# A change to a kernel

A Trainium2 kernel in raw Bass. Each change is traced through the code before it is run; then its result is given, and at the end why.

## The inputs

From the reference program:

~~~python
kernel_name = 'mk_vit_tower_d1_tok_img256_r4_a9f777'
~~~

The reference program's inputs, by name, type and shape:

~~~text
x: float32 [16, 1, 128, 512]
L0_tok_W: float32 [64, 64]
L0_tok_b: float32 [64]
L0_tok_pos_embed: float32 [1, 1024, 64]
L0_attn_kln_weight: float32 [8, 1, 8]
L0_attn_kln_bias: float32 [8, 1, 8]
L0_attn_vln_weight: float32 [8, 1, 8]
L0_attn_vln_bias: float32 [8, 1, 8]
L0_ffn_gate_w: float32 [64, 16]
L0_ffn_gate_b: float32 [16]
L0_ffn_w1: float32 [16, 64, 128]
L0_ffn_b1: float32 [16, 128]
L0_ffn_w2: float32 [16, 128, 64]
L0_ffn_b2: float32 [16, 64]
L0_ffn_gamma: float32 [64]
L0_ffn_beta: float32 [64]
~~~

## The kernel

This version passes the check below. Parts that the changes do not touch are left out, as marked.

~~~python
from contextlib import ExitStack
import concourse.bass as bass
from concourse import mybir
F32 = mybir.dt.float32
U32 = mybir.dt.uint32
ALU = mybir.AluOpType
ACT = mybir.ActivationFunctionType
AX_X = mybir.AxisListType.X
P = 128
B = 16
N = 1024
T = N // P
C = 64
# ... lines 14 to 17 left out
FH = 128
UN = P // NE
CHUNKS = FH // UN
W = 512
TILES = N // W
TT = W // P
STEP = CHUNKS * TILES
BANKS = 7
GRING = STEP
RRING = 4
EPS = 1e-5
TURN = 8
# ... lines 30 to 36 stand in the diff
    return g // TURN * len(POOL_SLOTS) + sum(x <= g % TURN for x in POOL_SLOTS)
def dve_gated(g):
    return g + 1 - pool_gated(g)
def has(batch):
    return 0 <= batch < B
def tower(nc, patches, tok_w, pos, vectors, kv_weight, kv_bias, per_row, w1, w2, b2, fixed, gates_turned,
          tokens_mem, x_mem, y_mem, embed_mem, out):
    with ExitStack() as ctx:
        def sb(name, shape, dt=F32):
            return ctx.enter_context(nc.sbuf_tensor(name, shape, dt))
        def sem(name):
            return ctx.enter_context(nc.semaphore(name))
        fixed_sb = sb("fixed_sb", [P, 2 * P + NE + T + 1])
        eye = fixed_sb[:, 0:P]
# ... lines 51 to 66 left out
        b1s = sb("b1s", [P, CHUNKS])
        w1f = sb("w1f", [P, CHUNKS * P])
        w2f = sb("w2f", [P, CHUNKS * C])
        nw2m = sb("nw2m", [P, CHUNKS])
        w2s = sb("w2s", [P, CHUNKS * C])
# ... lines 72 to 79 stand in the diff
        b2x = sb("b2x", [P, C])
        b2y = sb("b2y", [P, C])
        one8 = sb("one8", [P, T])
        epsc = sb("epsc", [P, 1])
        warm = sb("warm", [P, 1])
        xin = [sb(f"xin{i}", [P, W]) for i in range(2)]
# ... lines 86 to 98 left out
        den = sb("den", [P, GROUPS])
        rden = sb("rden", [P, GROUPS])
# ... lines 101 to 106 stand in the diff
        x32 = sb("x32", [P, T * C])
        y32 = sb("y32", [P, W])
        f = sb("f", [P, T * C])
# ... lines 110 to 112 left out
        am = sb("am", [P, 2 * C])
# ... lines 114 to 123 left out
        xs = [sb(f"xs{i}", [P, W]) for i in range(2)]
# ... lines 125 to 141 left out
        rl = [sb(f"rl{i}", [P, W]) for i in range(RRING)]
        hg = [sb(f"hg{i}", [P, W]) for i in range(GRING)]
        yt = sb("yt", [P, W])
# ... lines 145 to 159 left out
        ps = [ctx.enter_context(nc.psum_tensor(f"ps{i}", [P, W], F32)) for i in range(BANKS)]
        py = ctx.enter_context(nc.psum_tensor("py", [P, W], F32))
        pos_in, embed_in, ffn_in = sem("pos_in"), sem("embed_in"), sem("ffn_in")
# ... lines 163 to 170 stand in the diff
        embedded, h_ready, sums_ready, hmean_ready, mean1_ready = (
            sem(x) for x in ("embedded", "h_ready", "sums_ready", "hmean_ready", "mean1_ready"))
        sum1_ready, hc_ready, sq1_ready, hss_ready, sqt_ready, ss1_ready, std1_ready, hstd_ready = (
            sem(x) for x in ("sum1_ready", "hc_ready", "sq1_ready", "hss_ready", "sqt_ready",
                             "ss1_ready", "std1_ready", "hstd_ready"))
        rstd1_ready, den_ready, rden_ready, n_ready, hcen_ready = (
            sem(x) for x in ("rstd1_ready", "den_ready", "rden_ready", "n_ready", "hcen_ready"))
        ht_turned, ht_copied = sem("ht_turned"), sem("ht_copied")
        m_done, m_copied, t_done, t_copied, kv_done, am0_ready, am_ready = (
            sem(x) for x in ("m_done", "m_copied", "t_done", "t_copied", "kv_done", "am0_ready",
                             "am_ready"))
        attended, osc_ready, h2_ready, halves_ready, stats_ready = (
            sem(x) for x in ("attended", "osc_ready", "h2_ready", "halves_ready", "stats_ready"))
        std2_ready, nmean2_ready, rstd2_ready, shift2_ready, xn_ready, hb_ready = (
            sem(x) for x in ("std2_ready", "nmean2_ready", "rstd2_ready", "shift2_ready", "xn_ready",
                             "hb_ready"))
        x_turned, xs_ready = sem("x_turned"), sem("xs_ready")
        biased_ready = sem("biased_ready")
        logits_done, logit_ready, top_ready, topi_ready, topf_ready, gap_ready, egap_ready = (
            sem(x) for x in ("logits_done", "logit_ready", "top_ready", "topi_ready", "topf_ready",
                             "gap_ready", "egap_ready"))
        gden_ready, wt1_ready, wt2_ready, hits_ready, gats_ready, gates_ready = (
            sem(x) for x in ("gden_ready", "wt1_ready", "wt2_ready", "hits_ready", "gats_ready",
                             "gates_ready"))
        spread_ready = sem("spread_ready")
        g_turned, g_copied = sem("g_turned"), sem("g_copied")
        gates32_ready, gates_out, gates_in = (sem(x) for x in ("gates32_ready", "gates_out", "gates_in"))
        s_done, relu_done = sem("s_done"), sem("relu_done")
        gated_dve, gated_pool = sem("gated_dve"), sem("gated_pool")
        y_pairs = sem("y_pairs")
        x0_ready = sem("x0_ready")
        e32_ready, e_out, e_in = sem("e32_ready"), sem("e_out"), sem("e_in")
        ht32_ready, x32_ready, y32_ready = (sem(x) for x in ("ht32_ready", "x32_ready", "y32_ready"))
        ht_out, x_out, y_out, ht_in, x_in, f_in = (
            sem(x) for x in ("ht_out", "x_out", "y_out", "ht_in", "x_in", "f_in"))
        yc_ready, ss3_ready, std3_ready = (sem(x) for x in ("yc_ready", "ss3_ready", "std3_ready"))
        rstd3_ready, yn_ready, yg_ready, res_ready = (
            sem(x) for x in ("rstd3_ready", "yn_ready", "yg_ready", "res_ready"))
        y_half, end_copied, end_turned, end_y_ready, end_sq_ready, end_ss_ready = (
            sem(x) for x in ("y_half", "end_copied", "end_turned", "end_y_ready", "end_sq_ready", "end_ss_ready"))
        end_std_ready, end_rstd_ready, end_yg_ready, end_res_ready = (
            sem(x) for x in ("end_std_ready", "end_rstd_ready", "end_yg_ready", "end_res_ready"))
# ... lines 213 to 216 left out
        def wait(eng, s, value):
            if value > 0:
                eng.wait_ge(s, value)
# ... lines 220 to 244 left out
        def _(sp):
# ... lines 246 to 257 left out
            def gates_from_memory(k, par):
                sp.wait_ge(gates_out, 16 * k)
                wait(sp, y_pairs, CHUNKS * (k - 1))
# ... lines 261 to 272 left out
            def tokens_from_memory(k):
                sp.wait_ge(ht_out, P // 32 * 16 * (k - 2))
                sp.wait_ge(attended, k)
                sp.dma_start(ht[:, :], tokens_mem[:, :]).then_inc(ht_in, 16)
# ... lines 277 to 313 left out
            sp.dma_start(b1s[:, :], per_row[:, NE:NE + CHUNKS]).then_inc(b1_in, 16)
# ... lines 315 to 352 left out
        def _(pool):
# ... lines 354 to 360 left out
            def center_tokens(k):
# ... lines 362 to 367 left out
                nc.gpsimd.tensor_tensor(blocks(hcen), blocks(h[k % 3]), per_block(nmean1),
                                        ALU.add).then_inc(hcen_ready, 1)
            def add_attention(k):
# ... lines 371 to 373 left out
                nc.gpsimd.tensor_tensor(h2[:, :], osc[:, :], h[k % 3][:, :], ALU.add).then_inc(h2_ready, 1)
# ... lines 375 to 378 left out
            def gate_sum(k):
                pool.wait_ge(egap_ready, k + 1)
                wait(pool, wt1_ready, k)
                nc.gpsimd.tensor_tensor(gden[:, :], egap[:, :], one8[:, :], ALU.add).then_inc(gden_ready, 1)
            def experts(buf):
                return buf[:, :].rearrange("p (t e) -> p t e", e=NE)
            def weigh_experts(k):
                pool.wait_ge(wt1_ready, k + 1)
                pool.wait_ge(hits_ready, k + 1)
                if k == 1:
                    pool.wait_ge(spread_ready, 2)
# ... lines 390 to 398 left out
                if k > 0:
                    nc.gpsimd.tensor_tensor(gates[:, :], gat1[:, :], gat2[:, :], ALU.add).then_inc(gates_ready, 1)
# ... lines 401 to 406 left out
            def add_beta(k):
                pool.wait_ge(h2_ready, k + 1)
                wait(pool, res_ready, k - 3)
                nc.gpsimd.tensor_tensor(blocks(hb[k % 4]), blocks(h2), over_blocks(bet),
                                        ALU.add).then_inc(hb_ready, 1)
# ... lines 412 to 416 left out
            def add_residual(k):
                pool.wait_ge(yg_ready, k + 1)
                wait(pool, stored, 16 * k)
                nc.gpsimd.tensor_tensor(res[:, :], yg[:, :], hb[k % 4][:, :], ALU.add).then_inc(res_ready, 1)
            def gate_chunk(s, par, q):
                g = STEP * s + q
                n = pool_gated(g)
                pool.wait_ge(relu_done, n)
                wait(pool, y_pairs, (g - GRING) // 2 + 1)
                if s == 0:
                    pool.wait_ge(g_copied, 2)
                else:
                    pool.wait_ge(gates_in, UN * 16 * s)
                nc.gpsimd.tensor_tensor(pairs(hg[g % GRING]), pairs(rl[n % RRING]), gates_of(par, q % TILES),
                                        ALU.mult).then_inc(gated_pool, 1)
            def bias_products():
                pool.wait_ge(w2_in, 16)
                pool.wait_ge(b1_in, 16)
                nc.gpsimd.tensor_tensor(wb[:, :].rearrange("p (n c) -> p n c", c=C),
# ... lines 436 to 471 stand in the diff
                if s == 0:
                    add_beta(1)
                if has(s + 2):
                    add_attention(s + 2)
                if has(s + 1):
                    exp_gap(s + 1)
                    gate_sum(s + 1)
# ... lines 479 to 486 stand in the diff
                    times_gamma(s - 1)
                    add_residual(s - 1)
# ... lines 489 to 492 left out
        def _(act):
# ... lines 494 to 498 left out
            def square_heads(k):
                act.wait_ge(hc_ready, k + 1)
# ... lines 501 to 506 left out
            def roots(k):
                act.wait_ge(ss1_ready, k + 1)
                wait(act, rstd1_ready, k)
                wait(act, den_ready, k)
                nc.scalar.activation(std1[:, :], ss1[:, :], ACT.Sqrt, bias=epsc[:, 0:1],
                                     scale=1.0 / C).then_inc(std1_ready, 1)
                act.wait_ge(hss_ready, k + 1)
                nc.scalar.activation(hstd[:, :], hss[:, :], ACT.Sqrt,
# ... lines 515 to 522 stand in the diff
            def copy_t(k):
                act.wait_ge(t_done, k + 1)
                nc.scalar.activation(tm[:, :], ps[5][0:C + 1, 0:C], ACT.Copy).then_inc(t_copied, 1)
            def root_again(k):
                act.wait_ge(stats_ready, k + 1)
                wait(act, rstd2_ready, k)
                wait(act, shift2_ready, k)
                nc.scalar.activation(std2[:, :], stats2[:, :, 1], ACT.Sqrt,
                                     bias=epsc[:, 0:1]).then_inc(std2_ready, 1)
                nc.scalar.activation(nmean2[:, :], stats2[:, :, 0], ACT.Copy,
                                     scale=-1.0).then_inc(nmean2_ready, 1)
# ... lines 534 to 541 left out
                    last = nc.scalar.activation(xn[k % 3][:, block_of(t)], h2[:, block_of(t)], ACT.Identity,
                                                bias=shift2[:, t:t + 1], scale=rstd2[:, t:t + 1])
                last.then_inc(xn_ready, 1)
# ... lines 545 to 550 stand in the diff
                nc.scalar.activation(gates_of(par, half), pairs(ps[3 + half]), ACT.Copy).then_inc(g_copied, 1)
            def add_gate_bias_rows(k):
                act.wait_ge(logits_done, k + 1)
                nc.scalar.activation(ps[4][:, P:2 * P], ps[4][:, 0:P], ACT.Identity,
# ... lines 555 to 566 left out
            def scale_last(k):
                act.wait_ge(rstd3_ready, k + 1)
                wait(act, yg_ready, k)
                for t in range(T):
                    last = nc.scalar.activation(yn[:, block_of(t)], yc[:, block_of(t)], ACT.Copy,
                                                scale=rstd3[:, t:t + 1])
                last.then_inc(yn_ready, 1)
            def relu(s, q):
                g = STEP * s + q
                n = pool_gated(g)
                c = q // TILES
                act.wait_ge(s_done, g + 1)
                wait(act, gated_pool, n - RRING)
                nc.scalar.activation(rl[n % RRING][:, :], ps[bank_of(g)][:, :], ACT.Relu,
                                     bias=b1s[:, c:c + 1]).then_inc(relu_done, 1)
            def negate_b1():
                act.wait_ge(b1_in, 16)
                nc.scalar.activation(nb1[:, :], b1s[:, :], ACT.Copy, scale=-1.0).then_inc(nb1_ready, 1)
            def out_weight_means(first, last_c):
                if first == 0:
                    act.wait_ge(w2_in, 16)
                for c in range(first, last_c):
                    last = nc.scalar.activation(w2s[:, block_of(c)], w2f[:, block_of(c)], ACT.Copy, scale=-1.0 / C,
# ... lines 590 to 596 stand in the diff
                last.then_inc(centred, 1)
            square_heads(0)
            square_tokens(0)
            roots(0)
            copy_ht(0)
            negate_b1()
            out_weight_means(0, CHUNKS // 2)
            copy_m(0)
# ... lines 605 to 632 stand in the diff
                                root_again(1)
                            if pool_gated(q) == NORMALISE_AFTER:
                                normalise_again(1)
                if s == 0:
                    copy_x(1, 1, bank=1)
# ... lines 638 to 646 left out
                if has(s + 2):
                    root_again(s + 2)
                if has(s + 3):
                    roots(s + 3)
                if has(s + 2):
                    normalise_again(s + 2)
                if has(s + 3):
                    copy_m(s + 3)
                if has(s + 3):
                    copy_t(s + 3)
            pipeline(step)
            for half in range(2):
                act.wait_ge(y_half, half + 1)
                nc.scalar.activation(yt[:, half_of(half)], (py, ps[2])[half][:, 0:W // 2],
                                     ACT.Copy).then_inc(end_copied, 1)
# ... lines 662 to 668 left out
        def _(dve):
            dve.wait_ge(pos_in, 2 * 16)
            nc.vector.tensor_tensor(blocks(posb), blocks(posb), over_blocks(tokb),
                                    ALU.add).then_inc(pos_ready, 1)
# ... lines 673 to 680 left out
            def add_position(k, bank=6):
                dve.wait_ge(embedded, k + 1)
                wait(dve, h2_ready, k - 2)
                nc.vector.tensor_tensor(h[k % 3][:, :], ps[bank][:, :], posb[:, :], ALU.add).then_inc(h_ready, 1)
            def add_position_from_memory(k):
                dve.wait_ge(e_in, 16 * (k - 3))
                wait(dve, h2_ready, k - 2)
                nc.vector.tensor_tensor(h[k % 3][:, :], emb[:, :], posb[:, :], ALU.add).then_inc(h_ready, 1)
            def head_sums(k):
                dve.wait_ge(h_ready, k + 1)
                nc.vector.tensor_reduce(hsum[:, :], heads(h[k % 3]), AX_X, ALU.add).then_inc(sums_ready, 1)
            def token_sums(k):
                dve.wait_ge(sums_ready, k + 1)
                nc.vector.tensor_reduce(sum1[:, :], hsum[:, :].rearrange("p (t g) -> p t g", g=HEADS),
                                        AX_X, ALU.add).then_inc(sum1_ready, 1)
# ... lines 696 to 702 left out
            def center_heads(k):
                dve.wait_ge(hmean_ready, k + 1)
                nc.vector.tensor_tensor(heads(hc[k % 2]), heads(h[k % 3]), per_head(hmean),
                                        ALU.subtract).then_inc(hc_ready, 1)
            def head_squares(k):
                dve.wait_ge(sq1_ready, k + 1)
                wait(dve, hstd_ready, k)
                nc.vector.tensor_reduce(hss[:, :], heads(sq1), AX_X, ALU.add).then_inc(hss_ready, 1)
            def token_squares(k):
                dve.wait_ge(sqt_ready, k + 1)
                wait(dve, std1_ready, k)
                nc.vector.tensor_reduce(ss1[:, :], blocks(sqt), AX_X, ALU.add).then_inc(ss1_ready, 1)
            def groups(buf):
                return buf[:, :].rearrange("p (t g) -> p t g", g=HEADS)
            def token_scale(k, par):
                dve.wait_ge(std1_ready, k + 1)
                nc.vector.reciprocal(rstd1[par][:, :], std1[:, :]).then_inc(rstd1_ready, 1)
            def head_denominators(k):
                dve.wait_ge(std1_ready, k + 1)
                dve.wait_ge(hstd_ready, k + 1)
                nc.vector.scalar_tensor_tensor(groups(den), per_block(std1, HEADS), EPS, groups(hstd),
                                               ALU.mult, ALU.add).then_inc(den_ready, 1)
            def invert_heads(k):
                dve.wait_ge(den_ready, k + 1)
                nc.vector.reciprocal(rden[:, :], den[:, :]).then_inc(rden_ready, 1)
            def normalise_heads(k):
                dve.wait_ge(rden_ready, k + 1)
                wait(dve, m_done, k)
                nc.vector.tensor_tensor(
                    naug[:, :, 0:C].rearrange("p t (g d) -> p t g d", d=HD),
                    hc[k % 2][:, :].rearrange("p (t g d) -> p t g d", g=HEADS, d=HD),
                    rden[:, :].rearrange("p (t g) -> p t g", g=HEADS).unsqueeze(3)
                    .to_broadcast([P, T, HEADS, HD]), ALU.mult).then_inc(n_ready, 1)
            def attention_matrix(k):
                dve.wait_ge(kv_done, k + 1)
                nc.vector.tensor_tensor(am0[:, :].rearrange("p (n c) -> p n c", n=2),
                                        ps[5][:, 0:C].unsqueeze(1).to_broadcast([P, 2, C]),
                                        mask_n[:, :].rearrange("p (n c) -> p n c", n=2),
                                        ALU.mult).then_inc(am0_ready, 1)
            def add_identity(k):
                dve.wait_ge(am0_ready, k + 1)
                wait(dve, attended, k)
                nc.vector.tensor_tensor(am[:, :], am0[:, :], eye[:, :], ALU.add).then_inc(am_ready, 1)
            def scale_attention(k, par):
                dve.wait_ge(attended, k + 1)
# ... lines 748 to 767 left out
            def normalise_half_of_first():
# ... lines 769 to 772 left out
                last.then_inc(x0_ready, 1)
            def experts(buf):
                return buf[:, :].rearrange("p (t e) -> p t e", e=NE)
            def add_gate_bias(k):
                dve.wait_ge(logits_done, k + 1)
                nc.vector.tensor_tensor(experts(logit), ps[4][:, 0:T * NE].rearrange("p (t e) -> p t e", e=NE),
                                        over_blocks(gbias, NE), ALU.add).then_inc(logit_ready, 1)
            def turn_logits_32(k):
                dve.wait_ge(biased_ready, k)
                nc.vector.transpose(logit[:, :], ps[4][:, P:2 * P]).then_inc(logit_ready, 1)
# ... lines 783 to 817 left out
            def spread_gates(half):
# ... lines 819 to 822 left out
                nc.vector.tensor_tensor(spread[:, half * W:(half + 1) * W].rearrange("p (j u e) -> p j u e", u=UN, e=NE),
                                        each_unit(gat1), each_unit(gat2), ALU.add).then_inc(spread_ready, 1)
# ... lines 825 to 832 left out
            def turn_embedding_32(k):
                dve.wait_ge(embedded, k + 1)
                wait(dve, e_out, 8 * 16 * (k - 4))
                for n, bank in enumerate((6, 3)):
                    last = nc.vector.transpose(e32[:, n * W // 2:(n + 1) * W // 2], ps[bank][:, 0:W // 2])
                last.then_inc(e32_ready, 1)
            def turn_y_32(k):
                dve.wait_ge(y_pairs, CHUNKS * (k + 1))
                wait(dve, y_out, P // 32 * 16 * k)
                nc.vector.transpose(y32[:, :], py[:, :]).then_inc(y32_ready, 1)
# ... lines 843 to 846 left out
            def gate_chunk(s, par, q):
                g = STEP * s + q
                c = q // TILES
                dve.wait_ge(s_done, g + 1)
                wait(dve, y_pairs, (g - GRING) // 2 + 1)
                if s == 0:
                    dve.wait_ge(g_copied, q % TILES + 1)
                else:
                    dve.wait_ge(gates_in, UN * 16 * s)
                if s == 0 and q == 0:
                    dve.wait_ge(nb1_ready, 1)
                nc.vector.scalar_tensor_tensor(pairs(hg[g % GRING]), pairs(ps[bank_of(g)]), nb1[:, c:c + 1],
                                               gates_of(par, q % TILES), ALU.max, ALU.mult).then_inc(gated_dve, 1)
            def by_chunk(buf):
# ... lines 861 to 866 stand in the diff
                dve.wait_ge(bias_added, 2)
                nc.vector.tensor_reduce(b2m[:, :], b2c[:, :].rearrange("p (n c) -> p n c", c=C), AX_X,
                                        ALU.add).then_inc(bias_means, 1)
                dve.wait_ge(bias_means, 1)
                for n, row in enumerate((b2x, b2y)):
                    nc.vector.scalar_tensor_tensor(row[:, :], b2m[:, n:n + 1].to_broadcast([P, C]), -1.0 / C,
                                                   b2c[:, n * C:(n + 1) * C], ALU.mult,
                                                   ALU.add).then_inc(out_weights, 1)
            def add_ffn(k):
                dve.wait_ge(f_in, 16 * (k + 1))
                if k == 0:
                    dve.wait_ge(x0_ready, 1)
                dve.wait_ge(xn_ready, k + 1)
                wait(dve, yn_ready, k)
                nc.vector.tensor_tensor(yc[:, :], f[:, :], xn[k % 3][:, :], ALU.add).then_inc(yc_ready, 1)
# ... lines 882 to 885 left out
            add_position(0)
# ... lines 887 to 889 left out
            center_heads(0)
            add_position(1, bank=4)
            head_squares(0)
            token_squares(0)
            head_sums(1)
            token_scale(0, 0)
            head_denominators(0)
            invert_heads(0)
            normalise_heads(0)
            token_sums(1)
            token_mean(1)
            center_heads(1)
            add_position(2, bank=2)
            head_sums(2)
            attention_matrix(0)
            add_identity(0)
            token_sums(2)
            token_mean(2)
            head_squares(1)
            token_squares(1)
            scale_attention(0, 0)
# ... lines 911 to 944 stand in the diff
                    for q in range(STEP):
                        if not on_pool(q):
                            gate_chunk(s, par, q)
                        if q == 0 and s > 0 and has(s + 2):
# ... lines 949 to 958 stand in the diff
                    turn_logits_32(s + 1)
                if has(s + 2):
                    scale_attention(s + 2, par)
# ... lines 962 to 964 left out
                    top_places(s + 1)
                    places_as_floats(s + 1)
                if has(s - 1):
# ... lines 968 to 973 stand in the diff
                        add_position_from_memory(s + 3)
                    head_sums(s + 3)
                    token_sums(s + 3)
# ... lines 977 to 981 left out
                if has(s + 3):
                    center_heads(s + 3)
# ... lines 984 to 987 left out
                if has(s + 3):
                    head_squares(s + 3)
# ... lines 990 to 997 stand in the diff
                    invert_heads(s + 3)
                    normalise_heads(s + 3)
# ... lines 1000 to 1007 left out
            for half in range(2):
# ... lines 1009 to 1011 left out
                nc.vector.tensor_tensor(end_y[:, half_of(half)], ps[1 + 2 * half][:, 0:W // 2],
                                        xn[(B - 1) % 3][:, half_of(half)], ALU.add).then_inc(end_y_ready, 1)
                dve.wait_ge(end_sq_ready, half + 1)
                nc.vector.tensor_reduce(end_ss[:, few], end_sq[:, half_of(half)].rearrange("p (t c) -> p t c", c=C),
                                        AX_X, ALU.add).then_inc(end_ss_ready, 1)
# ... lines 1017 to 1025 left out
                nc.vector.tensor_tensor(end_res[:, half_of(half)], end_yg[:, half_of(half)],
                                        hb[(B - 1) % 4][:, half_of(half)], ALU.add).then_inc(end_res_ready, 1)
        @block.tensor
        def _(pe):
            pe.wait_ge(wt_in, 16)
            def slot_read(g):
                if on_pool(g):
                    pe.wait_ge(relu_done, pool_gated(g))
                else:
                    pe.wait_ge(gated_dve, dve_gated(g))
# ... lines 1036 to 1038 left out
            def embed_patches(k, par, bank=6):
                pe.wait_ge(loaded, 16 * (k + 1))
                if bank == 6:
                    wait(pe, osc_ready, k - 1)
                    wait(pe, h_ready, k)
                if k == 3:
                    pe.wait_ge(h_ready, 3)
                for j in range(TT):
                    last = nc.tensor.matmul(ps[bank][:, j * P:(j + 1) * P], xin[par][:, j * P:(j + 1) * P],
                                            wt[:, :], start=True, stop=True)
                last.then_inc(embedded, 1)
            def keep_busy(n):
                for _ in range(n):
                    nc.tensor.matmul(ps[0][:, 0:P], wt[:, :], wt[:, :], start=True, stop=True)
            def embed_channels(k, par):
                pe.wait_ge(loaded, 16 * (k + 1))
                pe.wait_ge(osc_ready, k - 1)
                for g in range(2):
                    for n, bank in enumerate((6, 3)):
                        rows = slice(n * C, (n + 1) * C)
                        last = nc.tensor.matmul(ps[bank][g * C:(g + 1) * C, 0:W // 2], wt[rows, rows],
# ... lines 1060 to 1062 left out
            def turn_tokens(k):
# ... lines 1064 to 1066 left out
                wait(pe, ht_copied, k)
                for j in range(TT):
                    last = nc.tensor.transpose(ps[1][:, j * P:(j + 1) * P], hcen[:, j * P:(j + 1) * P], eye[:, :])
                last.then_inc(ht_turned, 1)
            def gram(k):
                if k == 0:
                    pe.wait_ge(ones_ready, 2)
                pe.wait_ge(n_ready, k + 1)
                wait(pe, am0_ready, k)
                for t in range(T):
                    last = nc.tensor.matmul(ps[5][0:C + 1, 0:C + 1], naug[:, t, :], naug[:, t, :],
                                            start=(t == 0), stop=(t == T - 1))
                last.then_inc(m_done, 1)
            def times_v(k):
                if k == 0:
                    pe.wait_ge(kv_weights, 2)
                pe.wait_ge(m_copied, k + 1)
                nc.tensor.matmul(ps[5][0:C + 1, 0:C], maug[:, :], vaug[:, :], start=True,
                                 stop=True).then_inc(t_done, 1)
            def times_k(k):
                pe.wait_ge(t_copied, k + 1)
                nc.tensor.matmul(ps[5][:, 0:C], kaug[:, :], tm[:, :], start=True,
                                 stop=True).then_inc(kv_done, 1)
            def attention(k):
                pe.wait_ge(am_ready, k + 1)
                if k < 3:
                    pe.wait_ge(ht_copied, k + 1)
                else:
                    pe.wait_ge(ht_in, 16 * (k - 2))
                bank_after_slot(k - 2, 27)
                if k < 3:
# ... lines 1098 to 1104 stand in the diff
                if k < 2:
                    pe.wait_ge(xs_ready, k + 1)
                else:
                    pe.wait_ge(x_in, 16 * (k - 1))
            def turn_x(k, bank=4):
                pe.wait_ge(xn_ready, k + 1)
                if k == 0:
                    pe.wait_ge(x0_ready, 1)
                    pe.wait_ge(h_ready, 2)
                else:
                    bank_after_slot(k - 1, 29)
                for j in range(TT):
                    last = nc.tensor.transpose(ps[bank][:, j * P:(j + 1) * P], xn[k % 3][:, j * P:(j + 1) * P], eye[:, :])
                last.then_inc(x_turned, 1)
            def gate_logits(k, par):
                if k == 0:
                    pe.wait_ge(ffn_in, 3 * 16)
                x_in_place(k)
                bank_after_slot(k - 1, 25)
                if k == 0:
                    for j in range(TT):
                        last = nc.tensor.matmul(ps[4][:, 2 * j * NE:2 * (j + 1) * NE], xs[par][:, j * P:(j + 1) * P],
                                                gw2[:, :], start=True, stop=True)
                else:
                    for j in range(TT):
                        last = nc.tensor.matmul(ps[4][2 * j * NE:2 * (j + 1) * NE, 0:P], gw2[:, :],
                                                xs[par][:, j * P:(j + 1) * P], start=True, stop=True,
                                                skip_group_check=True)
                last.then_inc(logits_done, 1)
            def turn_gates(half):
                pe.wait_ge(spread_ready, half + 1)
                pe.wait_ge(logit_ready, 1)
                for j in range(TT):
                    b = TT * half + j
# ... lines 1139 to 1144 stand in the diff
                if n == 1 and s == 1:
                    pe.wait_ge(xs_ready, 2)
                if n == 2 and s == 0:
# ... lines 1148 to 1160 left out
            def hidden(s, par, q):
# ... lines 1162 to 1172 left out
                nc.tensor.matmul(ps[bank_of(g)][:, :], w1f[rows, c * P:(c + 1) * P], xs[par][rows, :],
                                 start=True, stop=True).then_inc(s_done, 1)
            def combine(s, par, c):
                g = STEP * s + TILES * c
                pe.wait_ge(gated_dve, dve_gated(g + 1))
                pe.wait_ge(gated_pool, pool_gated(g + 1))
# ... lines 1179 to 1185 stand in the diff
                                            skip_group_check=True)
                if c == CHUNKS - 2:
                    if s == 0:
                        pe.wait_ge(out_weights, 2)
                    for tile in range(TILES):
                        last = nc.tensor.matmul(py[tile * C:(tile + 1) * C, :], (b2x, b2y)[tile][:, :],
# ... lines 1192 to 1194 left out
            def combine_half(par, c, half):
                g = STEP * (B - 1) + TILES * c
                y = (py, ps[2])[half]
                pe.wait_ge(gated_dve, dve_gated(g + 1))
# ... lines 1199 to 1201 left out
                for tile in range(TILES):
                    last = nc.tensor.matmul(y[tile * C:(tile + 1) * C, 0:W // 2], w2s[:, c * C:(c + 1) * C],
                                            hg[(g + tile) % GRING][:, half_of(half)], start=c == 0,
                                            stop=c == CHUNKS - 1, skip_group_check=True)
                if c == CHUNKS - 2:
                    for tile in range(TILES):
                        nc.tensor.matmul(y[tile * C:(tile + 1) * C, 0:W // 2], (b2x, b2y)[tile][:, :],
                                         gates_of(par, tile, half * TT // 2, (half + 1) * TT // 2),
                                         start=False, stop=False, skip_group_check=True)
                if c == CHUNKS - 1:
                    last.then_inc(y_half, 1)
            def turn_half(half):
                pe.wait_ge(end_copied, half + 1)
                for j in range(TT // 2):
                    i = half * TT // 2 + j
                    last = nc.tensor.transpose(ps[1 + 2 * half][:, j * P:(j + 1) * P], yt[:, i * P:(i + 1) * P],
                                               eye[:, :])
                last.then_inc(end_turned, 1)
            keep_busy(6)
            embed_patches(0, 0)
            embed_patches(1, 1, bank=4)
            keep_busy(6)
            turn_tokens(0)
            embed_patches(2, 0, bank=2)
            keep_busy(4)
            gram(0)
            keep_busy(2)
            times_v(0)
            times_k(0)
# ... lines 1231 to 1253 stand in the diff
                        hidden(s, par, q)
                        if q == FIRST_SLOTS - 1 and s > 0 and has(s + 2):
                            times_k(s + 2)
                if s == 0:
                    turn_x(1, bank=1)
                    attention(2)
                    gate_logits(1, 1)
                else:
                    if has(s + 1):
                        gate_logits(s + 1, 1 - par)
                    if has(s + 2):
                        attention(s + 2)
                if has(s) and has(s + 1):
                    for c in range(CHUNKS):
                        combine(s, par, c)
                if has(s + 3):
                    gram(s + 3)
                if has(s + 4):
                    embed_channels(s + 4, par)
                if has(s + 3):
                    times_v(s + 3)
            pipeline(step)
            par = (B - 1) % 2
            for c in range(CHUNKS):
                combine_half(par, c, 0)
            for c in range(CHUNKS):
# ... lines 1280 to 1283 left out
def kernel(x, L0_tok_W, L0_tok_b, L0_tok_pos_embed, L0_attn_kln_weight, L0_attn_kln_bias,
# ... lines 1285 to 1290 left out
    w1 = np.asarray(L0_ffn_w1).reshape(NE, C, CHUNKS, UN).transpose(1, 2, 3, 0).reshape(C, CHUNKS * P)
# ... lines 1292 to 1332 left out
~~~

## The check

Each version is built for the chip and then run in the instruction-level simulator with its race detector on. The run must end, and the outputs must be finite and agree with the reference within bounds. A version can fail by a data race, a semaphore race, a deadlock, NaN or inf, wrong values, a read of memory that it has not written, or a refusal by the build. The simulator fills memory that was never written with NaN and refuses most reads of bytes that still belong to an earlier tile.

## Change 1, to the kernel above

~~~diff
--- before.py
+++ after.py
@@ -30,7 +30,7 @@
 AHEAD = 3
 FIRST_SLOTS = 2
 POOL_SLOTS = (1, 3, 5)
-STATISTICS_AFTER, ROOT_AFTER, SCALE_AFTER, SHIFT_AFTER, NORMALISE_AFTER = 3, 3, 7, 4, 6
+MATRIX_AFTER, STATISTICS_AFTER, ROOT_AFTER, SCALE_AFTER, SHIFT_AFTER, NORMALISE_AFTER = 2, 4, 3, 7, 4, 6
 def on_pool(g):
     return g % TURN in POOL_SLOTS
 def pool_gated(g):
@@ -72,8 +72,8 @@
         nb1 = sb("nb1", [P, CHUNKS])
         wb = sb("wb", [P, CHUNKS * C])
         wbs = sb("wbs", [P, C])
-        wbh = sb("wbh", [P, 2 * C])
-        wbt = wb[:, 3 * C:4 * C]
+        wbm = sb("wbm", [P, 4 * C])
+        wbt = wbm[:, 3 * C:4 * C]
         b2f = sb("b2f", [P, C])
         b2m = sb("b2m", [P, 2])
         b2c = sb("b2c", [P, 2 * C])
@@ -101,6 +101,7 @@
         naug = sb("naug", [P, T, C + 1])
         hcen = sb("hcen", [P, T * C])
         ht = sb("ht", [P, W])
+        ht_second = sb("ht_second", [P, W])
         ht32 = sb("ht32", [P, T * C])
         e32 = sb("e32", [P, W])
         emb = sb("emb", [P, T * C])
@@ -163,8 +164,8 @@
         wt_in, b1_in, w2_in, b2_in = sem("wt_in"), sem("b1_in"), sem("w2_in"), sem("b2_in")
         pos_ready, kv_weights, ones_ready, zero_ready = (
             sem(x) for x in ("pos_ready", "kv_weights", "ones_ready", "zero_ready"))
-        nb1_ready, nmeans_ready, centred, products_ready, products_folded, bias_summed, out_weights = (
-            sem(x) for x in ("nb1_ready", "nmeans_ready", "centred", "products_ready", "products_folded",
+        nb1_ready, nmeans_ready, centred, products_ready, folded, fold_copied, bias_summed, out_weights = (
+            sem(x) for x in ("nb1_ready", "nmeans_ready", "centred", "products_ready", "folded", "fold_copied",
                              "bias_summed", "out_weights"))
         bias_added, bias_means = sem("bias_added"), sem("bias_means")
         loaded, stored, one8_ready = sem("loaded"), sem("stored"), sem("one8_ready")
@@ -436,36 +437,23 @@
                                         w2f[:, :].rearrange("p (n c) -> p n c", c=C),
                                         b1s[:, :].unsqueeze(2).to_broadcast([P, CHUNKS, C]),
                                         ALU.mult).then_inc(products_ready, 1)
-            def bias_sums():
-                pool.wait_ge(products_ready, 1)
-                nc.gpsimd.tensor_tensor(wb[:, 0:8 * C], wb[:, 0:8 * C], wb[:, 8 * C:16 * C],
-                                        ALU.add).then_inc(products_folded, 1)
-                pool.wait_ge(products_folded, 1)
-                nc.gpsimd.tensor_tensor(wb[:, 0:4 * C], wb[:, 0:4 * C], wb[:, 4 * C:8 * C],
-                                        ALU.add).then_inc(products_folded, 1)
-                pool.wait_ge(products_folded, 2)
-                nc.gpsimd.tensor_tensor(wbh[:, :], wb[:, 0:2 * C], wb[:, 2 * C:4 * C],
-                                        ALU.add).then_inc(products_folded, 1)
-                pool.wait_ge(products_folded, 3)
-                nc.gpsimd.tensor_tensor(wbs[:, :], wbh[:, 0:C], wbh[:, C:2 * C], ALU.add).then_inc(bias_summed, 1)
             center_tokens(0)
             center_tokens(1)
             center_tokens(2)
             add_attention(0)
-            pool.wait_ge(hc_ready, 3)
             add_beta(0)
             shift_again(0)
-            pool.wait_ge(x0_ready, 1)
+            pool.wait_ge(n_ready, 2)
             bias_products()
             exp_gap(0)
             gate_sum(0)
             weigh_experts(0)
-            pool.wait_ge(spread_ready, 2)
+            gate_chunk(0, 0, POOL_SLOTS[0])
             add_attention(1)
             def step(s, par):
                 if has(s):
                     for q in range(STEP):
-                        if on_pool(q):
+                        if on_pool(q) and (s > 0 or q > POOL_SLOTS[0]):
                             gate_chunk(s, par, q)
                         if s == 0 and pool_gated(q) == SHIFT_AFTER and on_pool(q):
                             shift_again(1)
@@ -479,8 +467,6 @@
                     weigh_experts(s + 1)
                 if has(s + 3):
                     center_tokens(s + 3)
-                if s == 0:
-                    bias_sums()
                 if has(s + 2):
                     add_beta(s + 2)
                 if has(s - 1):
@@ -515,8 +501,9 @@
                                      scale=1.0 / (HD - 1)).then_inc(hstd_ready, 1)
             def copy_ht(k):
                 act.wait_ge(ht_turned, k + 1)
-                wait(act, attended, k)
-                nc.scalar.activation(ht[:, :], ps[1][:, :], ACT.Copy).then_inc(ht_copied, 1)
+                if k < 2:
+                    wait(act, attended, k)
+                nc.scalar.activation((ht, ht, ht_second)[k][:, :], ps[1][:, :], ACT.Copy).then_inc(ht_copied, 1)
             def copy_m(k):
                 act.wait_ge(m_done, k + 1)
                 nc.scalar.activation(maug[:, :], ps[5][0:C + 1, 0:C + 1], ACT.Copy).then_inc(m_copied, 1)
@@ -545,6 +532,9 @@
             def copy_x(k, par, bank=4):
                 act.wait_ge(x_turned, k + 1)
                 nc.scalar.activation(xs[par][:, :], ps[bank][:, :], ACT.Copy).then_inc(xs_ready, 1)
+            def copy_fold():
+                act.wait_ge(folded, 1)
+                nc.scalar.activation(wbm[:, :], py[:, 0:4 * C], ACT.Copy).then_inc(fold_copied, 1)
             def copy_gates(k, par, half):
                 act.wait_ge(g_turned, 2 * k + half + 1)
                 wait(act, y_pairs, CHUNKS * (k - 1))
@@ -590,7 +580,7 @@
                                                 accum_out=nw2m[:, c:c + 1])
                 last.then_inc(nmeans_ready, 1)
             def centre_out_weights(first, last_c):
-                act.wait_ge(nmeans_ready, 2)
+                act.wait_ge(nmeans_ready, 3)
                 for c in range(first, last_c):
                     last = nc.scalar.activation(w2s[:, block_of(c)], w2f[:, block_of(c)], ACT.Identity,
                                                 bias=nw2m[:, c:c + 1])
@@ -605,28 +595,31 @@
             copy_t(0)
             square_heads(1)
             square_tokens(1)
-            out_weight_means(CHUNKS // 2, CHUNKS)
+            out_weight_means(CHUNKS // 2, CHUNKS - 2)
             roots(1)
             copy_ht(1)
             square_tokens(2)
+            out_weight_means(CHUNKS - 2, CHUNKS)
+            root_again(0)
             square_heads(2)
-            root_again(0)
             normalise_again(0)
+            copy_x(0, 0)
+            roots(2)
+            centre_out_weights(0, CHUNKS // 2)
             copy_m(1)
-            roots(2)
-            copy_x(0, 0)
             copy_t(1)
-            centre_out_weights(0, CHUNKS // 2)
-            copy_m(2)
-            copy_t(2)
             copy_ht(2)
             centre_out_weights(CHUNKS // 2, CHUNKS)
             copy_gates(0, 0, 0)
             copy_gates(0, 0, 1)
+            relu(0, POOL_SLOTS[0])
+            copy_m(2)
+            copy_t(2)
+            copy_fold()
             def step(s, par):
                 if has(s):
                     for q in range(STEP):
-                        if on_pool(q):
+                        if on_pool(q) and (s > 0 or q > POOL_SLOTS[0]):
                             relu(s, q)
                         if s == 0 and on_pool(q):
                             if pool_gated(q) == ROOT_AFTER:
@@ -861,6 +854,9 @@
                 return buf[:, :].rearrange("p (n c) -> p n c", c=C)
             def out_bias():
                 dve.wait_ge(b2_in, 16)
+                dve.wait_ge(fold_copied, 1)
+                nc.vector.tensor_reduce(wbs[:, :], wbm[:, :].rearrange("p (m c) -> p c m", c=C), AX_X,
+                                        ALU.add).then_inc(bias_summed, 1)
                 dve.wait_ge(bias_summed, 1)
                 nc.vector.tensor_tensor(b2c[:, 0:C], wbs[:, :], b2f[:, :], ALU.add).then_inc(bias_added, 1)
                 nc.vector.tensor_tensor(b2c[:, C:2 * C], wbt, b2f[:, :], ALU.add).then_inc(bias_added, 1)
@@ -911,34 +907,32 @@
             token_scale(1, 1)
             head_denominators(1)
             invert_heads(1)
-            center_heads(2)
             statistics(0, 0)
             statistics(0, 1)
             aggregate(0)
-            normalise_heads(1)
+            center_heads(2)
             scale_again(0)
             normalise_half_of_first()
+            normalise_heads(1)
+            token_squares(2)
             head_squares(2)
-            token_squares(2)
-            add_position(3, bank=2)
-            token_scale(2, 0)
-            head_denominators(2)
-            invert_heads(2)
-            normalise_heads(2)
             add_gate_bias(0)
             top_values(0)
             top_gap(0)
-            attention_matrix(1)
-            add_identity(1)
+            add_position(3, bank=2)
             top_places(0)
             places_as_floats(0)
             mark_experts(0)
             first_weight(0)
             weigh_first_experts()
-            attention_matrix(2)
-            add_identity(2)
+            attention_matrix(1)
+            add_identity(1)
             spread_gates(0)
             spread_gates(1)
+            token_scale(2, 0)
+            head_denominators(2)
+            invert_heads(2)
+            normalise_heads(2)
             scale_attention(1, 1)
             def step(s, par):
                 if has(s):
@@ -949,10 +943,13 @@
                             attention_matrix(s + 2)
                             add_identity(s + 2)
                         if s == 0 and not on_pool(q):
+                            if dve_gated(q) == MATRIX_AFTER:
+                                attention_matrix(2)
                             if dve_gated(q) == STATISTICS_AFTER:
                                 statistics(1, 0)
                                 statistics(1, 1)
                                 aggregate(1)
+                                add_identity(2)
                             if dve_gated(q) == SCALE_AFTER:
                                 scale_again(1)
                 if has(s + 1):
@@ -968,6 +965,8 @@
                     add_ffn(s - 1)
                 if has(s + 1):
                     mark_experts(s + 1)
+                    if s == 0:
+                        out_bias()
                     first_weight(s + 1)
                 if has(s + 3):
                     if s > 0:
@@ -990,8 +989,6 @@
                     token_squares(s + 3)
                 if has(s + 2):
                     scale_again(s + 2)
-                if s == 0:
-                    out_bias()
                 if has(s + 3):
                     token_scale(s + 3, 1 - par)
                     head_denominators(s + 3)
@@ -1098,7 +1095,7 @@
                     pe.wait_ge(h_ready, k + 2)
                 wait(pe, osc_ready, k)
                 for j in range(TT):
-                    last = nc.tensor.matmul(ps[6][:, j * P:(j + 1) * P], ht[:, j * P:(j + 1) * P], am[:, :],
+                    last = nc.tensor.matmul(ps[6][:, j * P:(j + 1) * P], (ht_second if k == 2 else ht)[:, j * P:(j + 1) * P], am[:, :],
                                             start=True, stop=True)
                 last.then_inc(attended, 1)
             def x_in_place(k):
@@ -1139,6 +1136,12 @@
                     last = nc.tensor.transpose(ps[3 + half][:, j * P:(j + 1) * P],
                                                spread[:, b * P:(b + 1) * P], eye[:, :])
                 last.then_inc(g_turned, 1)
+            def fold_products():
+                pe.wait_ge(products_ready, 1)
+                for r in range(4):
+                    last = nc.tensor.matmul(py[:, 0:4 * C], eye[:, :], wb[:, 4 * C * r:4 * C * (r + 1)],
+                                            start=r == 0, stop=r == 3)
+                last.then_inc(folded, 1)
             def small_read(s, n):
                 if n == 1 and s == 0:
                     pe.wait_ge(ht_copied, 3)
@@ -1179,7 +1182,8 @@
                 if c == 0:
                     wait(pe, y32_ready, s)
                     if s == 0:
-                        pe.wait_ge(centred, 1)
+                        pe.wait_ge(centred, 2)
+                        pe.wait_ge(fold_copied, 1)
                 for tile in range(TILES):
                     last = nc.tensor.matmul(py[tile * C:(tile + 1) * C, :], w2s[:, c * C:(c + 1) * C],
                                             hg[(g + tile) % GRING][:, :], start=c == 0, stop=c == CHUNKS - 1,
@@ -1231,23 +1235,25 @@
             turn_tokens(1)
             attention(0)
             keep_busy(20)
+            embed_patches(3, 1, bank=2)
+            keep_busy(10)
+            turn_x(0)
+            keep_busy(5)
+            gate_logits(0, 0)
+            fold_products()
             gram(1)
-            embed_patches(3, 1, bank=2)
-            turn_x(0)
             times_v(1)
-            keep_busy(3)
-            gate_logits(0, 0)
+            keep_busy(2)
             times_k(1)
             turn_tokens(2)
-            keep_busy(2)
-            gram(2)
-            times_v(2)
-            attention(1)
-            times_k(2)
             for q in range(AHEAD):
                 hidden(0, 0, q)
             turn_gates(0)
             turn_gates(1)
+            attention(1)
+            gram(2)
+            times_v(2)
+            times_k(2)
             def step(s, par):
                 if has(s):
                     for q in range(AHEAD if s == 0 else 0, STEP):
~~~

### Trace

1. The diff, hunk by hunk.
- Constants: MATRIX_AFTER=2 is new; STATISTICS_AFTER goes from 3 to 4.
- Buffers: wbh (2C) goes, wbm (4C) comes, wbt is now wbm[:,3C:4C], and ht_second [P,512] is new.
- Semaphores: products_folded goes; folded and fold_copied are new.
- Pool: bias_sums is removed, the waits hc_ready 3, x0_ready 1 and spread_ready 2 are removed, n_ready 2 is added, and slot 1 is gated early.
- ACT: copy_ht(2) writes ht_second; copy_fold is new; nmeans_ready becomes 3; the prologue is reordered; relu(0,1) comes early.
- DVE: out_bias reduces wbm and moves; the prologue is reordered; attention_matrix(2) and add_identity(2) move into step 0.
- PE: attention(2) reads ht_second; fold_products goes to py; combine waits for centred 2 and fold_copied; the prologue is reordered.

2. Sizes: wb is 16C wide, so CHUNKS=16, UN=8, NE=16, TILES=2, STEP=32. SBUF grows by 2048+1024-512 = 2560 bytes per partition. The total cannot be formed, since many buffers are left out.

3. Does the fold give the same numbers? The old wbt after two halvings was the sum of chunks 3,7,11,15. The new matmul r reads wb[:,256r:256r+256], through `eye`, into py[:,0:256]; block m becomes chunks m, m+4, m+8, m+12. So wbm block 3 is the same set. wbs reduces "p (m c) -> p c m" over m, which sums all 16. Tile 0 is always gated by DVE and needs all chunks; tile 1 is on Pool unless c%4==3, so it needs block 3. Values agree apart from rounding. start=r==0 clears the bank's bits and the rest accumulate, as the Trainium skill's PSUM page describes. 256 fp32 columns fit one bank.

4. Who touches wb, py and wbm? wb is written only by bias_products, and PE waits for products_ready 1. ACT waits for folded 1, then copies all 256 columns. DVE waits for fold_copied 1. The first later writer of py is combine(0,0,0), which waits for fold_copied 1. DVE waits for bias_summed 1 on its own reduction before reading wbs. All operands are legal: GpSimd touches no PSUM.

5. Counts. out_weight_means runs over 0-8, 8-14 and 14-16, giving three increments, and the centring waits for 3. That covers all of nw2m and the WAW on w2s. centred receives two increments and combine waits for 2.

6. ht and ht_second. copy_ht(0) has no attended wait, copy_ht(1) waits for attended 1, and copy_ht(2) writes ht_second and needs no attended wait. attention(1) reads ht, still holding batch 1; attention(2) reads ht_second after ht_copied 3. tokens_from_memory(3) overwrites ht after attended 3, past attention(1). ps[1] before turn_tokens(2) is guarded by ht_copied 2.

7. Removed Pool waits. Can add_attention(1) overwrite h2 while normalise_half_of_first reads it, now that x0_ready is gone? Before it, Pool runs gate_chunk(0,0,1), waiting for g_copied 2. That comes from g_turned 2, spread_ready 2, logits_done 1, xs_ready 1, x_turned 1, and turn_x(0) waits for both x0_ready 1 and xn_ready 1. Every reader in that pair is ordered. spread_ready 2 is implied by the same chain, and weigh_experts(1) still has its own. hc_ready 3: add_beta(0) waits for h2_ready 1 and shift_again(0) reads batch 0 statistics; neither touches hc.

8. Deadlock over the prologue, early part. DVE's center_heads(2) needs hmean only; ACT's root_again(0) needs aggregate(0), placed before it; square_heads(2) needs hc_ready 3, which precedes scale_again(0). scale_again(0) follows std2. normalise_half_of_first follows Pool's shift_again(0), itself not behind anything of DVE's later code. normalise_heads(1) needs m_done 1. n_ready reaches 2, which frees bias_products, then fold_products, then gram(1). turn_x(0) and gate_logits(0) stand before the fold on PE and need normalise_again(0) and copy_x(0), which ACT reaches without roots(2).

9. Middle part. roots(2) needs token_squares(2) and head_squares(2), both directly after normalise_heads(1). add_gate_bias(0) has logits_done 1. add_position(3) needs embedded 4 and h2_ready 1; PE issued embed 3 already. attention_matrix(1) needs kv_done 2: copy_m(1) and copy_t(1) follow roots(2) and centring, nothing circular. hidden(0,0,1) needs ht_copied 3, from copy_ht(2) after turn_tokens(2). The condition printed for n==2 is left out; if it concerns ps[2], add_position(3) is before anything waiting on hidden.

10. Late part. spread_gates needs gat1 and gat2, with no later PE work. turn_gates and copy_gates follow. relu(0,1): g=1, n=1, s_done 2 met. Pool then gates slot 1 into hg[1]. attention(1) needs am_ready 2, h_ready 3, osc_ready 1. normalise_heads(2) needs m_done 2; scale_attention(1) needs attended 2, which PE gives before gram(2). gram(2) needs n_ready 3 and am0_ready 2. copy_m(2), copy_t(2) and times_k(2) follow. copy_fold's folded 1 is long past.

11. Step 0 on DVE. dve_gated is 1 at q=0, 2 at q=2, 3 at q=4, 4 at q=6. attention_matrix(2) runs after q=2 with kv_done 3 from PE's prologue. If hidden in bank 5 waits for am0_ready 3 (bank guard left out), that is met before q=5 matters. Statistics of 1 run after q=6; the first seven hidden slots need no slot recycled. add_identity(2) needs attended 2 and am0_ready 3. ACT stops after relu q=5 in root_again(1) until stats_ready 2; DVE q=6 needs only s_done 7, so it frees. scale_again(1) comes after q=10 (11-4=7); hidden 10 reuses slot 3, relu_done 2, already done. No cycle.

12. The skip condition `s > 0 or q > POOL_SLOTS[0]` stands on both Pool and ACT, so relu_done and gated_pool both keep n=1 once. At q=3, n=2 and the ring rl[2] is free.

13. out_bias after mark_experts(1): DVE has passed turn_logits_32(1) and scale_attention(2), needing logits_done 2 and attended 3, which PE issues before combine. combine(0) at c=14 waits for out_weights 2, and DVE gets there without combine. attention(2) needs am_ready 3, set after q=6.

14. Same-engine hazards from moves: head_denominators(2) waits for std1_ready 3, and rden through den_ready 3. roots(2) waits for rstd1_ready 2 and den_ready 2. hc[0] is rewritten by center_heads(2) after normalise_heads(0), whose n_ready fed gram(0) and the whole attention chain DVE waited on. am0 is rewritten after attended 2, which required am_ready 2. h[0] is rewritten after h2_ready 1.

15. Weighing. No fault was found. The riskiest new access is PE's write of py in fold_products against combine and copy_fold; `act.wait_ge(folded, 1)` and `pe.wait_ge(fold_copied, 1)` close it. What remains open is the left-out small_read and add_attention lines and the SBUF total. The forecast is a pass.

Verdict before the run: it passes the check (chance of passing: 86 in 100).

### Result

The version passed the check.

## Why change 1 passed

A near version deadlocked:

~~~text
DeadlockException: Deadlock detected!
simulate(): machine quiescent with 16 timeline(s) still parked — deadlock:
  Core 0: ACT waits for PE, PE waits for ACT.
  Core 0: ACT is stuck at I-2300 (Activation, kernel.py:539): g_turned (Sem179) is 0 and must be >= 1. PE I-6945 (Matmult, kernel.py:1134) would add 1, but comes 6 instructions after I-6937, where PE is stuck; 1 more instruction would add to it.
  Core 0: PE is stuck at I-6937 (Matmult, kernel.py:1174): ht_copied (Sem143) is 2 and must be >= 3. ACT I-2307 (Activation, kernel.py:504) would add 1, but comes 4 instructions after I-2300, where ACT is stuck.
[cut]
~~~

From that version to this one:

~~~diff
--- before.py
+++ after.py
@@ -102,4 +102,5 @@
         hcen = sb("hcen", [P, T * C])
         ht = sb("ht", [P, W])
+        ht_second = sb("ht_second", [P, W])
         ht32 = sb("ht32", [P, T * C])
         e32 = sb("e32", [P, W])
@@ -501,6 +502,7 @@
             def copy_ht(k):
                 act.wait_ge(ht_turned, k + 1)
-                wait(act, attended, k)
-                nc.scalar.activation(ht[:, :], ps[1][:, :], ACT.Copy).then_inc(ht_copied, 1)
+                if k < 2:
+                    wait(act, attended, k)
+                nc.scalar.activation((ht, ht, ht_second)[k][:, :], ps[1][:, :], ACT.Copy).then_inc(ht_copied, 1)
             def copy_m(k):
                 act.wait_ge(m_done, k + 1)
@@ -607,9 +609,9 @@
             copy_m(1)
             copy_t(1)
+            copy_ht(2)
             centre_out_weights(CHUNKS // 2, CHUNKS)
             copy_gates(0, 0, 0)
             copy_gates(0, 0, 1)
             relu(0, POOL_SLOTS[0])
-            copy_ht(2)
             copy_m(2)
             copy_t(2)
@@ -1094,5 +1096,5 @@
                 wait(pe, osc_ready, k)
                 for j in range(TT):
-                    last = nc.tensor.matmul(ps[6][:, j * P:(j + 1) * P], ht[:, j * P:(j + 1) * P], am[:, :],
+                    last = nc.tensor.matmul(ps[6][:, j * P:(j + 1) * P], (ht_second if k == 2 else ht)[:, j * P:(j + 1) * P], am[:, :],
                                             start=True, stop=True)
                 last.then_inc(attended, 1)
~~~

The easiest break is the loop between PE and ACT around the third token copy. In its prologue PE issues `turn_tokens(2)`, then `hidden(0, 0, q)` for q = 0 to 2, then `turn_gates`, and only then `attention(1)`. The printed `pe.wait_ge(ht_copied, 3)` in `small_read` holds PE at a hidden slot.

In the near version ACT issued `copy_ht(2)` after both `copy_gates` and the early relu. The message shows ACT stuck at I-2300 with `g_turned` 0 of 1, and PE stuck at I-6937 with `ht_copied` 2 of 3. Each missing increment stood behind the other engine's blocked instruction.

This version issues `copy_ht(2)` before `copy_gates(0, 0, 0)`. That move alone would leave `wait(act, attended, k)` asking for `attended` 2. The increment comes from `attention(1)`, behind the same hidden slots, so the loop would close again (not run).

`if k < 2:` drops that wait, and `ht_second` makes dropping it sound: `attention(1)` still reads batch 1 from `ht`, while batch 2 lands elsewhere. `attention(2)` reads `(ht_second if k == 2 else ht)` after `ht_copied` 3. The deciding rule comes from the code and the message: an engine blocked at a wait does not reach its later increments.

The trace in hindsight. The forecast was right. Step 6 gives the buffer half: `copy_ht(2)` needs no `attended` wait and both reads get their own batch. Step 9 gives the `ht_copied` 3 wait, but neither step says that `copy_ht(2)` must precede `copy_gates` on ACT, which is what the near version's run shows. Step 15 ranks the fold in `py` as riskiest instead; its wait does stand in the code.

Steps 9 and 11 leaned on left-out bank guards and on the bank map, and step 2 could not total SBUF. The pass settles for this version that the space suffices and that the unseen waits cause no deadlock. It does not settle the chip.

To carry over. When a copy moves ahead of work that another engine awaits, follow each wait it carries to its increment on the other queue. If a wait is dropped because a new buffer replaces the shared one, check that every reader picks the right buffer.
